# A change to a kernel

A Trainium2 kernel in raw Bass. Each change is traced through the code before it is run; then its result is given, and at the end why.

## The inputs

From the reference program:

~~~python
kernel_name = 'mk_hybrid_d1_jaxref_r8_02cb15'
~~~

The reference program's inputs, by name, type and shape:

~~~text
L0_attn_a_x: float32 [2, 1024, 256]
L0_attn_a_w_qkv: float32 [256, 288]
L0_attn_a_b_qkv: float32 [288]
L0_attn_a_w_fc: float32 [256, 256]
L0_attn_a_b_fc: float32 [256]
L0_attn_b_Wq: float32 [256, 256]
L0_attn_b_Wk: float32 [256, 256]
L0_attn_b_Wv: float32 [256, 256]
L0_attn_b_Wo: float32 [256, 256]
L0_ffn_w12: float32 [8, 256, 256]
L0_ffn_w3: float32 [8, 256, 128]
L0_ffn_router_w: float32 [8, 256]
L0_ffn_expert_bias: float32 [8]
L0_ffn_sw1: float32 [1024, 256]
L0_ffn_sw2: float32 [1024, 256]
L0_ffn_sw3: float32 [256, 1024]
~~~

## The kernel

This version passes the check below. Parts that the changes do not touch are left out, as marked.

~~~python
from contextlib import ExitStack
import numpy as np
import concourse.bass as bass
from concourse import mybir
F32 = mybir.dt.float32
F32R = mybir.dt.float32r
BF16 = mybir.dt.bfloat16
U16 = mybir.dt.uint16
U32 = mybir.dt.uint32
ACT = mybir.ActivationFunctionType
ALU = mybir.AluOpType
AX = mybir.AxisListType
NB, N, E = 2, 1024, 256
H, D = 16, 16
P = 128
T = NB * N
TT = T // P
CH = 512
NCH = T // CH
TC = CH // P
# ... lines 21 to 24 left out
HALF = QT // 2
# ... lines 26 to 30 left out
SPAIRS = (2 * T // P + NEXP) // 2
# ... lines 32 to 41 left out
ROUTE_BEHIND = {3: (0,), 4: (1,), 5: (2,), 6: (4, 5), 7: (6,), 13: (7,), 14: (8,), 15: (9,)}
FIND_BEHIND = {8: (0, 1, 2), 9: (3,), 10: (4,), 11: (5,), 12: (6,), 13: (7,)}
FIND = 10
UNIT_IN_ROUTED = 4
EXPERT_BEHIND = {12: 6, 14: 7}
COMBINE_BEHIND = [{18: 3, 19: 3, 20: 3, 21: 1, 22: 3, 23: 3, 24: 1, 25: 1, 26: 1, 27: 3, 28: 3, 29: 3, 30: 3, 31: 1},
                  {**{e: 3 for e in range(18, 28)}, 28: 2}]
STATS_BEHIND = {21: 0, 24: 1}
NORMAL_BEHIND = {25: 0, 26: 1}
TURNED = {27: 0, 28: 1}
ROOTS_BEHIND = 18
WIDTH = 3 * E
# ... lines 54 to 59 stand in the diff
FAR = -32768.0
GROUPS = [(0, 3), (3, 2), (5, 1)]
LOAD_BEHIND = [1, 9, 17]
SBANKS = 3
KM_BANKS = (0, 1, 2)
SU_BANKS = (3, 6, 7)
def score_units():
    units = []
    for qt in range(QT):
        if qt >= HALF:
            units += [(qt, 0, j, 1, CH, False) for j in range(4)]
        width = P * (qt % HALF + 1)
        share = min(4, CH // width)
# ... lines 73 to 78 stand in the diff
                ((0, 1),), ((1, 1),), ((4, 1),), ((2, 1),), ((5, 1), (7, 1)), ((6, 1),), ((3, 1),)]
LATER_BLOCKS = [((0, 0),), ((0, 1),), ((1, 0), (3, 0)), ((4, 1),), ((2, 0), (6, 1)), ((1, 1),), ((5, 1), (7, 1)), ((2, 1),), ((3, 1),)]
HALF_BLOCKS = 3
HALF_PIECES = 4 * HALF_BLOCKS
FIRST_PIECES = 4 * len(FIRST_BLOCKS)
RING_OF_BLOCKS = 4
def blocks(s):
    return LATER_BLOCKS if s else FIRST_BLOCKS
def spans(s, q):
    found, at = [], 0
    for kt, part in blocks(s)[q]:
        lo, hi = max(CH * part, P * kt), CH * (part + 1)
        found.append((kt, part, lo, hi, at))
        at += hi - lo
    return found
def width_of(s, q):
    return sum(hi - lo for _, _, lo, hi, _ in spans(s, q))
def diagonals(s, q):
    return [at for kt, _, lo, _, at in spans(s, q) if lo == P * kt]
def masked_blocks(s):
    return [q for q in range(len(blocks(s))) if diagonals(s, q)]
def last_of(s, part):
    return max((q, i) for q, block in enumerate(blocks(s)) for i, (_, a) in enumerate(block) if a == part)
def block_base(S):
    return len(LATER_BLOCKS) * S + (len(FIRST_BLOCKS) - len(LATER_BLOCKS)) * len(range(0, S, STEPS))
def piece_base(S):
    return 4 * block_base(S)
def place_of_block(i):
# ... lines 107 to 112 stand in the diff
    cost = np.array([share * width + P for _, _, _, share, width, _ in SU] + [4 * CH], float)
    through = np.cumsum(cost) / cost.sum()
    behind = [[] for _ in at]
    left = range(BEFORE_PIECES[l], len(SU))
    for i, u in enumerate(left):
        behind[(SECOND_AT[l] - 1) * i // len(left)].append((0, u))
    behind[SECOND_AT[l]] += [(1, 0), (0, NSU - 1)]
    for i in range(AHEAD[l]):
        behind[SECOND_AT[l] + (HALF_PIECES - SECOND_AT[l]) * i // AHEAD[l]].append((1, 1 + i))
    n = HALF_PIECES
    for u in range(1 + AHEAD[l], NSU):
        t = at[SECOND_AT[l]] + (SECOND_BY - at[SECOND_AT[l]]) * (u - AHEAD[l]) / (NSU - 1 - AHEAD[l])
        while at[n] < t - 1e-9:
            n += 1
        behind[n].append((1, u))
    for s in range(2, STEPS):
        for u, t in enumerate(s - 1 - lead + through):
            while at[n] < t - 1e-9 or u > 1 and n < FIRST_PIECES - 1:
# ... lines 131 to 145 left out
PBUFS = 6
# ... lines 147 to 152 left out
def qkv_index(l, c, m):
    return (l and NCH * len(QKV[0])) + QKV_ORDER[l].index((c, m))
PART_KINDS = [QKV[l][m][0] for l in range(2) for _ in range(NCH) for m in range(SPLIT[l])]
# ... lines 156 to 169 left out
def wait(eng, sem, count):
    if not isinstance(count, int) or count > 0:
        eng.wait_ge(sem, count)
# ... lines 173 to 178 left out
def program(nc, x, w_a, b_a, fc_a, b_fc, w_b, fc_b, w_units, router, ebias, iota, consts, slopes, krows, out):
# ... lines 180 to 185 left out
    inverses = nc.dram_tensor("inverses", (2 * STEPS, 2, 4, CH), F32).ap()
    k_parts = [nc.dram_tensor(f"k_parts{l}", (NB, 3, D, (1, H)[l], N), BF16).ap() for l in range(2)]
    rows = nc.dram_tensor("rows", (T, E), F32).ap()
    outs = nc.dram_tensor("outs", (SLOTS, E), F32).ap()
    rows_v = rows.rearrange("(t p) e -> p t e", p=P)
    outs_v = outs.rearrange("(i a p) e -> i p a e", a=2, p=P)
    with ExitStack() as ctx:
        def sb(name, shape, dt):
            return ctx.enter_context(nc.sbuf_tensor(name, shape, dt))
        def sem(name):
            return ctx.enter_context(nc.semaphore(name))
        xs = sb("xs", [P, TT, E], F32)
        st = sb("st", [P, TT, 6], F32)
        mv = sb("mv", [P, TT, 2], F32)
        ve = sb("ve", [P, TT], F32)
# ... lines 201 to 211 stand in the diff
        bias_fc = sb("bias_fc", [P, E], F32)
        rt_h, rt_l = (sb(f"rt_{n}", [P, KE, P], F32R) for n in "hl")
        ebb = sb("ebb", [P, NEXP], F32)
        steps_in = sb("steps_in", [P, NEXP + TT + 2 * SPAIRS + P + 1], F32)
        iota8, tile_starts, tile_nos = steps_in[:, 0:NEXP], steps_in[:, NEXP:NEXP + TT], steps_in[:, NEXP + TT:NEXP + TT + 2 * SPAIRS]
        columns, own_row = steps_in[:, NEXP + TT + 2 * SPAIRS:-1], steps_in[:, -1:]
        share = sb("share", [P, 2, TT], F32)
        posf = sb("posf", [P, 2, TT], F32)
        pos = sb("pos", [P, 2, TT], U32)
        pos_part = sb("pos_part", [P, 2, 2 * TT], U32)
        pos_partf = sb("pos_partf", [P, 2, 2 * TT], F32)
        source_f = sb("source_f", [P, 2 * SPAIRS], F32)
        source = sb("source", [P, 2 * SPAIRS], U32)
        tail = sb("tail", [P, 2 * SPAIRS, NEXP], F32)
        owner = sb("owner", [P, 2, 2 * SPAIRS], F32)
        offset = sb("offset", [P, 2 * SPAIRS], U32)
        mc = sb("mc", [P, 2, 4, QT], F32)
        mab = sb("mab", [P, 2, 2, 4, HALF], F32)
        nmx = sb("nmx", [32, 2, 3, P], BF16)
        nmr = sb("nmr", [32, P], F32)
        sums = sb("sums", [P, 2, 2, CH // 32], F32)
        kb = 1024
        size = [32 * kb, 32 * kb, 48 * kb, 32 * kb, 8 * kb, 4 * kb, 6 * kb]
        base = [((nc.sbuf_base + 63) // 64) * 64]
        for n in size:
            base.append(base[-1] + n)
        ctx.enter_context(nc.sbuf_tensor("arena", [P, base[-1] - nc.sbuf_base], mybir.dt.uint8))
        def region(r, plan):
            at, found = base[r], []
            for name, shape, dt in plan:
                found.append(nc.alloc_sbuf_tensor_at(name, shape, dt, offset=at))
                at += int(np.prod(shape[1:])) * (2 if dt == BF16 else 4)
            assert at <= base[r] + size[r], (name, at - base[r])
            return found
        (pt,) = region(0, [("pt", [P, 2, 4, N], F32)])
        xt_h, xt_l = region(0, [(f"xt_{n}", [P, KE, T], F32R) for n in "hl"])
        ot, inv = region(1, [("ot", [P, G // 2, T], F32), ("inv", [P, 2, N], F32)])
        yb, yr, hml = region(1, [("yb", [P, 2, CH], F32), ("yr", [P, 2, CH], F32), ("hml", [P, PBUFS, 3, CH], BF16)])
        (wexp_raw,) = region(1, [("wexp_raw", [P, NEXP * WIDTH], F32)])
        (wexp_l,) = region(1, [("wexp_l", [P, NEXP * WIDTH], F32R)])
        at = base[1] + 24 * kb
        sc, sel, eq0, eq1, top, idx = (
            nc.alloc_sbuf_tensor_at(n, [P, TT, NEXP], U32 if n == "idx" else F32, offset=at + 512 * m)
            for m, n in enumerate(("sc", "sel", "eq0", "eq1", "top", "idx")))
        rank, filled, cum, chosen, over = (nc.alloc_sbuf_tensor_at(n, [P, NEXP, TT], F32, offset=at + 3072 + 512 * m)
# ... lines 257 to 262 stand in the diff
        (wu_raw,) = region(2, [("wu_raw", [P, RING, 2, WIDTH], F32)])
        hf, sg = (nc.alloc_sbuf_tensor_at(n, [P, 2, CH], F32, offset=base[2] + (24 + 4 * m) * kb)
                  for m, n in enumerate(("hf", "sg")))
        hh, hl = (nc.alloc_sbuf_tensor_at(n, [P, 2, CH], F32R, offset=base[2] + (32 + 4 * m) * kb)
                  for m, n in enumerate(("hh", "hl")))
        rows_out = nc.alloc_sbuf_tensor_at("rows_out", [P, 3, 2, E], F32, offset=base[2] + 40 * kb)
        in_tile = nc.alloc_sbuf_tensor_at("in_tile", [P, 2 * TT, P], BF16, offset=base[2] + 40 * kb)
        xn2 = nc.alloc_sbuf_tensor_at("xn2", [P, 2, TC, E], F32, offset=base[2] + 40 * kb)
        back = nc.alloc_sbuf_tensor_at("back", [P, GBUFS, E], F32, offset=base[2] + 40 * kb)
        (vp,) = region(3, [("vp", [P, TT, H, 32], F32)])
        wexp_h, rx_h, rx_l = region(3, [("wexp_h", [P, NEXP * WIDTH], F32R), ("rx_h", [P, 2, KE, 2 * P], F32R),
                                        ("rx_l", [P, 2, KE, 2 * P], F32R)])
        at_tile = nc.alloc_sbuf_tensor_at("at_tile", [P, 2 * TT, 2, 2 * SPAIRS], BF16, offset=base[3] + 24 * kb)
        is_tile = nc.alloc_sbuf_tensor_at("is_tile", [P, 2 * TT, 2 * SPAIRS], BF16, offset=base[3] + 29 * kb)
        sg8 = nc.alloc_sbuf_tensor_at("sg8", [NEXP, NCH, CH], F32, offset=base[3] + 24 * kb)
# ... lines 278 to 283 left out
        st_ps = [ctx.enter_context(nc.psum_tensor(f"st_ps{n}", [P, N], F32)) for n in range(2)]
        o_ps = ctx.enter_context(nc.psum_tensor("o_ps", [P, N], F32))
        su_ps = [ctx.enter_context(nc.psum_tensor(f"su_ps{n}", [P, CH], F32)) for n in range(2)]
        bank = [st_ps[0][:, 0:CH], st_ps[0][:, CH:N], st_ps[1][:, 0:CH], st_ps[1][:, CH:N],
                o_ps[:, 0:CH], o_ps[:, CH:N], su_ps[0][:, :], su_ps[1][:, :]]
# ... lines 289 to 291 left out
        const_ready, w_split, ones_set = sem("const_ready"), sem("w_split"), sem("ones_set")
# ... lines 293 to 315 left out
        su_ready, su_used, mc_done, nm_step, nm_done = (sem(n) for n in ("su_ready", "su_used", "mc_done", "nm_step", "nm_done"))
# ... lines 317 to 331 left out
        def first_queries(rows, half):
            return qs[rows, 0, :, :].rearrange("p j n -> p (j n)")[:, 4 * CH * half:4 * CH * half + 4 * CH].rearrange("p (j n) -> p j n", j=4)
        def query_columns(s, rows, j, lo, hi):
            if s == 0:
                return first_queries(rows, lo // CH)[:, j, lo % CH:lo % CH + hi - lo]
            return qs[rows, s % SBANKS, j, lo:hi]
        def exponentials(S, q):
            own, at = divmod((block_base(S) + q) % RING_OF_BLOCKS, 2)
            return pt[:, own, :, CH * at:CH * at + CH]
# ... lines 341 to 352 left out
        def qkv_bank(n):
            first = NCH * len(QKV[0])
            return bank[4 + n % 4] if n < first else bank[(n - first) % 3]
        rank_bank, found_bank = (bank[2 * ((e + 1) % 2)] for e in (RANK_AT, FIND_AT))
        def tr_bank(p, c, k):
            if p == 2:
                return bank[KE * c + k], None
            i = KE * c + k
            if p % 2:
                return bank[i if c < 2 else (6 + k if c == 2 else 2 + k)], None
            return bank[i % 4], i - 4 if i >= 4 else None
# ... lines 364 to 379 left out
        def _(sp):
            for c in range(NCH):
                sp.dma_start(xs[:, TC * c:TC * c + TC, :], x_v[:, TC * c:TC * c + TC, :]).then_inc(x_in[c], 16)
                if c == 0:
                    sp.dma_start(cst[:, :, :], consts).then_inc(const_in, 16)
# ... lines 385 to 394 left out
            def send_parts(l, c):
                for m in range(SPLIT[l]):
# ... lines 397 to 403 left out
                    sp.dma_start(dst[rows * mt:rows * mt + rows, :, CH * late:CH * late + CH],
# ... lines 405 to 424 left out
            def load_gates():
                at = slice(ROWS + ALIBI + 3, ROWS + ALIBI + 3 + GATES)
                r = G % SBANKS
                sp.dma_start(ks[at, r, :, :].bitcast(U16), krows[ALIBI + 3:ALIBI + 3 + GATES, :].unsqueeze(1).to_broadcast([GATES, 4, N])).then_inc(gates_in, 16)
                sp.dma_start(qs[at, r, :, :].bitcast(U16), krows[ALIBI + 3 + GATES:, :].unsqueeze(1).to_broadcast([GATES, 4, N])).then_inc(gates_in, 16)
            def load_half(l, half):
# ... lines 431 to 433 left out
                cols = slice(CH * half, CH * half + CH)
# ... lines 435 to 454 left out
            def gather_sums(S, part):
                sp.wait_ge(ou_done, 2 * S + part + 1)
                sp.dma_start(sums[:, 0, part, :], ou[D * (1 - S % 2):P:32, CH * part:CH * part + CH]).then_inc(sums_in, 16)
            def spread_inverses(S, part):
# ... lines 459 to 463 left out
                for j in range(4):
                    row = 32 * j + D * (S % 2)
                    sp.dma_start(inv[row:row + D, S % 2, CH * part:CH * part + CH],
# ... lines 467 to 563 left out
        def _(pool):
            pool.memset(mhalf[:, :], -0.5).then_inc(ones_set, 1)
            pool.memset(zero[:, :], 0.0).then_inc(ones_set, 1)
            def rstds(p, first=0, end=NCH):
                for c in range(first, end):
                    t = slice(TC * c, TC * c + TC)
                    pool.wait_ge(ln_aggr, TT * p + TC * (c + 1))
                    pool.tensor_scalar(ve[:, t], mv[:, t, 1], EPS, None, ALU.add).then_inc(ln_var, 1)
# ... lines 572 to 581 left out
            def mask_exponentials(l, s):
                S = step_no(l, s)
                for i, q in enumerate(masked_blocks(s)):
                    if masks_after(l, s):
                        own = exponentials(S, q)
                        pool.wait_ge(p_ready, piece_base(S) + 4 * q + 4)
                        for at in diagonals(s, q):
                            block = own[:, :, at:at + P]
                            pool.affine_select(block, block, [[0, 4], [1, P]], ALU.is_ge, 0.0, base=0, channel_multiplier=-1).then_inc(masked, 1)
# ... lines 591 to 599 left out
                    elif s and i in DIVIDE_BEHIND:
                        divide(l, s - 1, DIVIDE_BEHIND.index(i))
# ... lines 602 to 612 left out
            def divide(l, s, part):
                b, g = divmod(s, G)
                n0 = N * b + CH * part
                half = slice(CH * part, CH * part + CH)
                pool.wait_ge(inv_in, 64 * (2 * step_no(l, s) + part + 1))
                own = ot[:, g // 2, n0:n0 + CH]
                if g % 2 == 0:
                    pool.tensor_tensor(own, ou[:, half], inv[:, 0, half], ALU.mult).then_inc(ot_done, 1)
                else:
# ... lines 622 to 624 left out
                    pool.tensor_tensor(own, own, ou[:, half], ALU.add).then_inc(ot_done, 1)
            def add_bias(first, end):
                pool.wait_ge(wfc_in, 32)
                for t in range(first, end):
                    pool.wait_ge(xn_done, t + 1)
                    pool.tensor_tensor(xs[:, t, :], xs[:, t, :], bias_fc[:, :], ALU.add).then_inc(bias_added, 1)
# ... lines 631 to 660 left out
            def gather(f):
                for b, count in enumerate(outs_count(SPAIRS * (f + 1))):
                    pool.wait_ge(outs_out[b], count)
                for n in range(2 * TT):
                    t, j = divmod(n, 2)
                    wait(pool, combined, 2 * TT * f + n - GBUFS + 1)
# ... lines 667 to 702 left out
        def _(pe):
            def transpose_chunk(p, c):
# ... lines 705 to 709 left out
                for k in range(KE):
# ... lines 711 to 713 left out
                    for t in range(TC):
                        last = pe.transpose(out_b[:, P * t:P * t + P], normal_rows(p, c)[:, t, P * k:P * k + P], ident)
                    last.then_inc(tr_done, 1)
            def qkv_group(l, c, m):
                kind, mt = QKV[l][m]
                tok = slice(CH * c, CH * c + CH)
# ... lines 720 to 727 left out
                if l == 0:
                    wait(pe, rest_done, n - 3)
# ... lines 730 to 743 left out
            def qkv_a():
                transpose_chunk(0, 0)
                for c in range(NCH):
# ... lines 747 to 757 left out
                    for t in range(TC):
                        last = pe.transpose(bank[4 + n % 4][:, 32 * t:32 * t + 32],
                                            yb[0:32, c % 2, P * t:P * t + P], ident[0:32, 0:32])
                    last.then_inc(vt_done, 1)
            def qkv_b():
                pe.wait_ge(w_split, 6)
                pe.wait_ge(h_done, FS)
                for c, m in QKV_ORDER[1]:
                    if c >= 2 and m == 0:
                        pe.wait_ge(xtl_done, KE * (2 * NCH + c + 1))
                    qkv_group(1, c, m)
                    if (c, m) in TURN_BEHIND:
                        transpose_chunk(2, TURN_BEHIND[c, m])
                    for u in range(*UNITS_BEHIND_GROUP.get((c, m), (0, 0))):
                        query_major(1, 0, u)
                    if (c, m) == FIRST_BEHIND:
                        transpose_half(1, 0)
# ... lines 775 to 781 stand in the diff
                    if l == 0 and s == G:
                        pe.wait_ge(keys_in[1], 16 * (len(GROUPS) + 1))
                if s == 0 and u in (0, FIRST_HALF):
                    pe.wait_ge(half_in[u // FIRST_HALF], 16 * (2 * len(GROUPS) * (l + 1) + l))
                if s == 0 and u == 0:
                    pe.wait_ge(keys_in[0], 16 * (l + 1))
                    if l:
                        pe.wait_ge(xtl_done, KE * (2 * NCH + NCH))
                if l == 0 and s == 0 and u in (1, 2):
                    pe.wait_ge(rest_done, split_index(0, NCH - 1, u) + 1)
                out_b = bank[SU_BANKS[n % len(SU_BANKS)]]
                wait(pe, su_used, n - len(SU_BANKS) + 1)
                rows = ROWS + l * ALIBI
                for a in range(share):
# ... lines 796 to 803 stand in the diff
                S = step_no(l, 0)
                if half:
                    pe.wait_ge(mc_done, S + 1)
                else:
                    pe.wait_ge(su_used, unit_base(S) + FIRST_HALF)
                if l == 0 and half == 0:
                    pe.wait_ge(vc_done, NCH)
                if l and half == 0:
                    pe.wait_ge(xtl_done, KE * (2 * NCH + NCH))
                pe.transpose(bank[4 + half][0:16, 0:P], mab[:, 1, half, :, :].rearrange("p j t -> p (j t)"), ident).then_inc(turned_half, 1)
            def transpose_maxima(l, s):
                S = step_no(l, s)
                n = unit_base(S) + NSU - 1
                pe.wait_ge(mc_done, S + 1)
                pe.wait_ge(su_used, n - len(SU_BANKS) + 1)
                pe.transpose(bank[SU_BANKS[n % len(SU_BANKS)]][0:32, 0:P], mc[:, S % 2, :, :].rearrange("p j t -> p (j t)"), ident).then_inc(su_ready, 1)
            def key_major(l, s, q, j):
# ... lines 821 to 827 left out
                wait(pe, p_ready, n - len(KM_BANKS) + 1)
                rows = ROWS + l * ALIBI + 3 + gated_step(l, s) * GATES
                out_b = bank[KM_BANKS[n % len(KM_BANKS)]]
                for kt, part, lo, hi, at in spans(s, q):
                    diagonal = lo == P * kt and not masks_after(l, s)
                    last = pe.matmul(out_b[:, at:at + hi - lo], key_stack(l, s)(j)[0:rows, P * kt:P * kt + P],
                                     query_columns(s, slice(0, rows), j, lo, hi), start=True, stop=not diagonal)
                    if diagonal:
                        last = pe.matmul(out_b[:, at:at + P], identb, mask_k, start=False, stop=True)
                last.then_inc(st_ready, 1)
            def values(l, s, q):
# ... lines 839 to 843 left out
                for i, (kt, part, lo, hi, at) in enumerate(spans(s, q)):
                    if kt == 0:
                        wait(pe, ou_done, 2 * S - 1 + part)
                    for j in range(4):
                        last = pe.matmul(o_ps[32 * j:32 * j + 32, lo:hi], vp[:, QT * b + kt, 4 * g + j if l else 4 * (g % 2), :],
                                         exponentials(S, q)[:, j, at:at + hi - lo], start=kt == 0, stop=(q, i) == last_of(s, part))
                last.then_inc(pv_done, 1)
            def attention(l):
# ... lines 852 to 859 left out
                for n in range(piece_base(STEPS)):
# ... lines 861 to 869 left out
                    for ahead, u in UNITS_BEHIND[l][n]:
                        if u < len(SU):
# ... lines 872 to 880 left out
            def output_projection(l, tt):
                n, t = divmod(TT * l + tt, 2)
                if tt == 0:
                    pe.wait_ge(wfc_in, 16 * (l + 2))
                    pe.wait_ge(su_used, unit_base(STEPS * (l + 1)))
# ... lines 886 to 889 left out
                for i in range(G // 2):
                    last = pe.matmul(bank[6 + n % 2][:, E * t:E * t + E], ot[:, i, P * tt:P * tt + P], wfc[:, i, :],
# ... lines 892 to 894 left out
            def route(f, c):
# ... lines 896 to 899 left out
                tok = slice(CH * c, CH * c + CH)
                split_product(pe, bank[4 + c], [(rt_h[:, k, :], rt_l[:, k, :], xt_h[:, k, tok], xt_l[:, k, tok])
                                                for k in range(KE)]).then_inc(rt_done, 1)
            def transpose_scores(f):
                pe.wait_ge(sig_done, NCH * (f + 1))
                for t in range(TT):
                    last = pe.transpose(bank[6][:, NEXP * t:NEXP * t + NEXP], sg8[:, t // TC, P * (t % TC):P * (t % TC) + P], ident[0:NEXP, 0:NEXP])
# ... lines 907 to 930 left out
            def up(f, e):
# ... lines 932 to 934 left out
                _, r = unit_turn(f, m)
                tok = slice(CH * c, CH * c + CH)
# ... lines 937 to 940 left out
                wait(pe, h_done, s - 1)
# ... lines 942 to 951 left out
                for a, ready in enumerate((g_ready, u_ready)):
                    split_product(pe, bank[2 * (e % 2) + a], [
                        (wu[:, r, 0, E * a + P * k:E * a + P * k + P], wu[:, r, 1, E * a + P * k:E * a + P * k + P],
                         xt_h[:, k, tok], xt_l[:, k, tok]) for k in range(KE)]).then_inc(ready, 1)
            def down(f, e):
                s = FS * f + e
                u, c = ITEMS[e]
                _, r = unit_turn(f, unit_of(e))
# ... lines 960 to 968 left out
                for t in range(TC):
                    ts = slice(P * t, P * t + P)
                    out_b = bank[4 + 2 * (c % 2) + t // 2][:, E * (t % 2):E * (t % 2) + E]
# ... lines 972 to 979 left out
            def count_ranks(f):
# ... lines 981 to 983 left out
                pe.matmul(rank_bank[:, 0:TT * NEXP], before_it, taken, start=True, stop=True)
                pe.matmul(rank_bank[:, TT * NEXP:2 * TT * NEXP], all_ones, taken, start=True, stop=True).then_inc(rank_done, 1)
# ... lines 986 to 992 left out
            def routed(f):
                at = {}
                def turn_rows(i):
# ... lines 996 to 1001 left out
                    for a in range(2):
                        for k in range(KE):
                            last = pe.transpose(bank[n % 2][:, 2 * P * k + P * a:2 * P * k + P * a + P],
                                                rows_in[:, n % RPAIRS, a, P * k:P * k + P], ident)
                    last.then_inc(rtr_done, 1)
                def up_rows(i):
# ... lines 1008 to 1012 left out
                    _, (at[2 * i], at[2 * i + 1]) = nc.values_load_multi_w_load_instructions(
                        offset[0:1, 2 * i:2 * i + 2], [mybir.EngineType.PE], min_val=0, max_val=WIDTH * (NEXP - 1),
                        skip_runtime_bounds_check_because="VectorE takes the minimum with the last expert's place", bass_reorder=False)
                    pe.wait_ge(rxl_done, n + 1)
                    wait(pe, rh_done, n - 1)
                    for a in range(2):
                        ts = slice(P * a, P * a + P)
                        w = at[2 * i + a]
                        last = split_product(pe, bank[2 + n % 2][:, E * a:E * a + E], [
# ... lines 1022 to 1024 left out
                def turn_hidden(i):
# ... lines 1026 to 1031 left out
                    for a in range(2):
                        last = pe.transpose(bank[4 + n % 2][:, P * a:P * a + P], rh[:, n % 2, a, :], ident)
                    last.then_inc(rht_done, 1)
                def down_rows(i):
# ... lines 1036 to 1041 left out
                    for a in range(2):
                        ts = slice(P * a, P * a + P)
                        w = at.pop(2 * i + a)
                        last = split_product(pe, bank[6 + n % 2][:, E * a:E * a + E], [
# ... lines 1046 to 1074 left out
            pe.wait_ge(const_ready, 3)
# ... lines 1076 to 1085 left out
        def _(act):
            def x_hi(p, c):
                for k in range(KE):
                    n = KE * (NCH * p + c) + k
                    act.wait_ge(tr_done, n + 1)
                    act.copy(xt_h[:, k, CH * c:CH * c + CH], tr_bank(p, c, k)[0]).then_inc(xth_done, 1)
            def qkv(l):
# ... lines 1093 to 1095 left out
                for c, m in QKV_ORDER[l]:
# ... lines 1097 to 1099 left out
                    src = qkv_bank(n)
                    if kind == "v":
                        act.wait_ge(vp_set, 1)
                        tt = TC * c + 2 * mt
                        values = src.rearrange("p (t g o m) -> p t g o m", t=2, o=2, m=4 * D)
                        for t in range(2):
                            for odd in range(2):
                                dst = vp[:, tt + t, :, D * odd:D * odd + D].rearrange("p (g o j) d -> p g o j d", o=2, j=4)
                                last = act.copy(dst[:, :, odd, :, :],
                                                values[:, t, :, odd, :].rearrange("p g (j d) -> p g j d", d=D))
                        last.then_inc(values_taken, 1)
                    else:
                        y = split_index(l, c, m)
                        bias = {"bias": bias_a[:, m:m + 1]} if l == 0 else {}
                        wait(act, parts_out[y % PBUFS], 16 * (y // PBUFS))
                        act.activation(hml[:, y % PBUFS, part_slot(y, 0), :], src, ACT.Identity, **bias).then_inc(high_done, 1)
                        if kind == "kv":
                            wait(act, vt_done, c - 1)
                            act.activation(yb[0:32, c % 2, :], src[0:32, :], ACT.Identity, bias=bias_a[0:32, m:m + 1]).then_inc(kv_copied, 1)
# ... lines 1119 to 1127 left out
            def middle(y):
                act.wait_ge(rest_done, y + 1)
                act.copy(hml[:, y % PBUFS, 1, :], yr[:, y % 2, :]).then_inc(mid_done, 1)
# ... lines 1131 to 1144 left out
            def attention(l):
                def take_output(S, part):
                    act.wait_ge(pv_done, block_base(S) + 1 + last_of(S % STEPS, part)[0])
                    wait(act, ot_done, 2 * S + part - 1)
                    act.copy(ou[:, CH * part:CH * part + CH], o_ps[:, CH * part:CH * part + CH]).then_inc(ou_done, 1)
                for s in range(STEPS):
                    S = step_no(l, s)
                    for n in range(4 * len(blocks(s))):
# ... lines 1153 to 1155 left out
                        wait(act, pv_done, block_base(S) + q - RING_OF_BLOCKS + 1)
                        act.activation(exponentials(S, q)[:, j, 0:width_of(s, q)], bank[KM_BANKS[i % len(KM_BANKS)]][:, 0:width_of(s, q)], ACT.Exp,
                                       scale=1 / np.sqrt(D)).then_inc(p_ready, 1)
                        if 1 <= s < STEPS - 2 and n in LOAD_BEHIND:
                            load_stack(l, s + 2, LOAD_BEHIND.index(n))
# ... lines 1161 to 1165 left out
            def route(f, first, end):
                for c in range(first, end):
                    act.wait_ge(rt_done, NCH * f + c + 1)
                    act.activation(sg8[:, c, :], bank[4 + c][0:NEXP, :], ACT.Sigmoid).then_inc(sig_done, 1)
            def gate(f, e):
                s = FS * f + e
                act.wait_ge(g_ready, s + 1)
                wait(act, h_done, s - 1)
                act.activation(sg[:, e % 2, :], bank[2 * (e % 2)], ACT.Silu).then_inc(silu_done, 1)
                if f == 0 and e in TURNED:
                    x_hi(2, TURNED[e])
            def high(f, e):
                s = FS * f + e
                act.wait_ge(h_done, s + 1)
                wait(act, down_done, s - 1)
                act.copy(hh[:, e % 2, :], hf[:, e % 2, :]).then_inc(hh_done, 1)
# ... lines 1182 to 1195 left out
            def routed(f):
                def rows_high(i):
                    n = SPAIRS * f + i
                    act.wait_ge(rtr_done, n + 1)
                    wait(act, rup_done, n - 1)
                    act.copy(rx_h[:, n % 2, :, :].rearrange("p k m -> p (k m)"), bank[n % 2]).then_inc(rxh_done, 1)
                def gate_rows(i):
                    n = SPAIRS * f + i
                    act.wait_ge(rup_done, n + 1)
                    wait(act, rh_done, n - 1)
                    act.activation(rsg[:, n % 2, :, :], bank[2 + n % 2].rearrange("p (a g m) -> p a g m", a=2, g=2)[:, :, 0, :],
                                   ACT.Silu).then_inc(rsilu_done, 1)
                def hidden_high(i):
                    n = SPAIRS * f + i
                    act.wait_ge(rht_done, n + 1)
                    wait(act, rdown_done, n - 1)
                    act.copy(rh_h[:, n % 2, :], bank[4 + n % 2][:, 0:2 * P]).then_inc(rhh_done, 1)
                def take_rows(i):
                    n = SPAIRS * f + i
                    act.wait_ge(rdown_done, n + 1)
                    wait(act, outs_out[n % 3], 16 * (n // 3))
                    act.copy(rows_out[:, n % 3, :, :].rearrange("p a e -> p (a e)"), bank[6 + n % 2]).then_inc(ry_done, 1)
# ... lines 1218 to 1234 left out
            def unit_high(f, n):
                turn, r = unit_turn(f, n)
                act.wait_ge(unit_in[r], 16 * (turn + 1))
                act.copy(wu[:, r, 0, :], wu_raw[:, r, 1, :]).then_inc(unit_high_done, 1)
            def expert_high(f, e):
                cols = slice(WIDTH * e, WIDTH * e + WIDTH)
                act.wait_ge(wexp_in[e], 16 * (f + 1))
                act.copy(wexp_h[:, cols], wexp_raw[:, cols]).then_inc(exp_high_done, 1)
            def unit_item(f, e):
                gate(f, e)
                high(f, e)
                if e in EXPERT_BEHIND:
                    expert_high(f, EXPERT_BEHIND[e])
                if e % 2 and RING <= (e + 3) // 2 < 2 * SHARED and e != 2 * SHARED - 1:
                    unit_high(f, (e + 3) // 2)
            def feed_forward(f):
                for e in range(OPENING, 2 * SHARED):
                    unit_item(f, e)
                routed(f)
                for e in range(2 * SHARED, FS):
                    unit_item(f, e)
            act.wait_ge(ones_set, 2)
# ... lines 1257 to 1263 stand in the diff
            act.copy(wp_h[:, :, 0:3 * P], wraw[:, :, 0:3 * P]).then_inc(w_split, 1)
            act.wait_ge(bias_in, 16)
            for l in range(2):
                qkv(l)
                attention(l)
                between(l)
                feed_forward(l)
        @block.vector
        def _(dve):
            def stats(p, c):
                if p == 0:
# ... lines 1275 to 1285 left out
            def normalise(p, c):
                dve.wait_ge(ln_rstd, NCH * p + c + 1)
                if p % 2 == 0 or c < 2:
                    wait(dve, tr_done, KE * (NCH * p + c - 1))
# ... lines 1290 to 1293 left out
            def lows(p, c):
                for k in range(KE):
                    n = KE * (NCH * p + c) + k
                    dve.wait_ge(xth_done, n + 1)
                    dve.tensor_tensor(xt_l[:, k, CH * c:CH * c + CH], tr_bank(p, c, k)[0],
                                      xt_h[:, k, CH * c:CH * c + CH].bitcast(F32), ALU.subtract).then_inc(xtl_done, 1)
            def split(l, c, m):
                y = split_index(l, c, m)
                src, high = qkv_bank(qkv_index(l, c, m)), hml[:, y % PBUFS, part_slot(y, 0), :]
# ... lines 1303 to 1305 left out
                wait(dve, parts_done, y - 1)
                if l == 0:
                    dve.scalar_tensor_tensor(yr[:, y % 2, :], src, bias_a[:, m:m + 1], high, ALU.add, ALU.subtract).then_inc(rest_done, 1)
                else:
                    dve.tensor_tensor(yr[:, y % 2, :], src, high, ALU.subtract).then_inc(rest_done, 1)
            def take_values(c):
                n = qkv_index(0, c, 0)
                dve.wait_ge(vt_done, c + 1)
                src = bank[4 + n % 4][:, 0:32 * TC].rearrange("p (t m) -> p t m", m=32)[:, :, D:32]
                dve.tensor_copy(vp[:, TC * c:TC * c + TC, 0, 0:D], src)
                dve.tensor_copy(vp[:, TC * c:TC * c + TC, 4, D:32], src).then_inc(vc_done, 1)
# ... lines 1317 to 1368 left out
                maxima(1, 0, 6, FIRST_HALF + 1)
                half_parts(1, 0)
                maxima(1, 0, FIRST_HALF + 1, 14)
                split(1, 3, 0)
                maxima(1, 0, 14, 17)
                split(1, 3, 1)
                maxima(1, 0, 17, 20)
                split(1, 3, 2)
                maxima(1, 0, 20, 23)
                split(1, 3, 3)
                maxima(1, 0, 23, NSU - 1)
            def maxima(l, s, first, end):
# ... lines 1381 to 1387 stand in the diff
                if s == 0 and qt < HALF:
                    to = mab[:, 1, 0, j0:j0 + share, qt]
                elif qt < HALF:
# ... lines 1391 to 1398 stand in the diff
                dve.scalar_tensor_tensor(nmr[rows, :], src, -1.0, nmx[rows, a, 0, :], ALU.mult, ALU.subtract).then_inc(taken, 1)
                dve.wait_ge(taken, count)
                dve.tensor_copy(nmx[rows, a, 1, :], nmr[rows, :]).then_inc(nm_step, 1)
                dve.wait_ge(nm_step, 2 * done)
                dve.tensor_tensor(nmx[rows, a, 2, :], nmr[rows, :], nmx[rows, a, 1, :], ALU.subtract).then_inc(nm_done, 1)
            def half_parts(l, half):
                S = step_no(l, 0)
                if half:
                    dve.wait_ge(su_used, unit_base(S) + NSU - 1)
                    dve.tensor_tensor(mab[:, 1, 1, :, :], mab[:, 0, 0, :, :], mab[:, 0, 1, :, :], ALU.max).then_inc(mc_done, 1)
                    maximum(l, 1, 0)
                dve.wait_ge(turned_half, 2 * l + half + 1)
                negative_parts(bank[4 + half][0:16, 0:P], slice(0, 16), half, half_taken, 2 * l + half + 1, maxima_count(l, 0, half))
            def maxima_parts(l, s):
                S = step_no(l, s)
                n = unit_base(S) + NSU - 1
                a = S % 2
                dve.wait_ge(su_used, n)
                dve.tensor_tensor(mc[:, a, :, HALF:QT], mab[:, a, 0, :, :], mab[:, a, 1, :, :], ALU.max).then_inc(mc_done, 1)
                dve.wait_ge(su_ready, n + 1)
                negative_parts(bank[SU_BANKS[n % len(SU_BANKS)]][0:32, 0:P], slice(0, 32), a, su_used, n + 1, maxima_count(l, s, 0))
# ... lines 1420 to 1422 left out
            def divide_last(l, part):
                n0 = N * (NB - 1) + CH * part
                half = slice(CH * part, CH * part + CH)
# ... lines 1426 to 1428 left out
                own = ot[:, G // 2 - 1, n0:n0 + CH]
                dve.tensor_tensor(ou[:, half], ou[:, half], inv[:, 1, half], ALU.mult).then_inc(odd_done, 1)
                dve.wait_ge(odd_done, 2 * l + part + 1)
                dve.tensor_tensor(own, own, ou[:, half], ALU.add).then_inc(ot_done, 1)
# ... lines 1433 to 1448 left out
            def add_projection(l, q):
# ... lines 1450 to 1454 left out
                dve.tensor_tensor(pair, bank[6 + n % 2], pair, ALU.add).then_inc(fc_added, 1)
            def between(l):
# ... lines 1457 to 1485 left out
                dve.tensor_copy(sc[:, :, :].rearrange("p t e -> p (t e)"), bank[6][:, 0:TT * NEXP]).then_inc(rt_used, 1)
            def route(f, stage):
# ... lines 1488 to 1495 left out
                if stage == 0:
                    dve.wait_ge(router_in, 32)
                    dve.wait_ge(rt_used, f + 1)
                    dve.tensor_tensor(sel[:, :, :], sc[:, :, :], each(ebb[:, :]), ALU.add).then_inc(rt_step, 1)
# ... lines 1500 to 1507 left out
                if stage == 2:
# ... lines 1509 to 1514 left out
                    dve.tensor_tensor(by_token(chosen[:, :, :]), eq0[:, :, :], eq1[:, :, :], ALU.add).then_inc(rt_step, 1)
# ... lines 1516 to 1520 left out
                if stage == 4:
                    dve.wait_ge(rank_used, f + 1)
                    dve.tensor_tensor_scan(cum[:, :, :].rearrange("p e t -> p (e t)"), all_ones, filled[:, :, :].rearrange("p e t -> p (e t)"),
                                           0.0, ALU.mult, ALU.add).then_inc(rt_step, 1)
                    dve.tensor_reduce(few[:, 0, :], filled[:, :, :], AX.X, ALU.add).then_inc(rt_step, 1)
# ... lines 1526 to 1530 left out
                if stage == 5:
                    dve.wait_ge(rt_step, done)
                    dve.tensor_reduce(few[:, 2, :], over[:, :, :], AX.X, ALU.add).then_inc(rt_step, 1)
                    dve.tensor_tensor(cum[:, :, :], cum[:, :, :], filled[:, :, :], ALU.subtract).then_inc(rt_step, 1)
                    dve.wait_ge(rt_step, done + 2)
                    dve.tensor_tensor_scan(few[:, 3, :], all_ones[:, 0:NEXP], few[:, 2, :], 0.0, ALU.mult, ALU.add).then_inc(rt_step, 1)
                    dve.tensor_tensor(cum[:, :, :], cum[:, :, :], rank[:, :, :], ALU.add).then_inc(rt_step, 1)
# ... lines 1538 to 1542 left out
                    dve.tensor_tensor(cum[:, :, :], cum[:, :, :], few[:, 5, :].unsqueeze(2).to_broadcast([P, NEXP, TT]), ALU.add).then_inc(rt_step, 1)
                done += 7
                if stage == 6:
# ... lines 1546 to 1549 left out
                    dve.tensor_reduce(posf[:, 0, :], sel[:, :, :], AX.X, ALU.add).then_inc(rt_step, 1)
                    dve.tensor_reduce(posf[:, 1, :], top[:, :, :], AX.X, ALU.add).then_inc(rt_step, 1)
# ... lines 1552 to 1554 left out
                if stage == 7:
# ... lines 1556 to 1558 left out
                    dve.tensor_reduce(ssum[:, 0, :], eq0[:, :, :], AX.X, ALU.add).then_inc(rt_step, 1)
                    dve.tensor_reduce(ssum[:, 1, :], eq1[:, :, :], AX.X, ALU.add).then_inc(rt_step, 1)
                done += 4
                if stage == 8:
# ... lines 1563 to 1565 left out
                    dve.tensor_reduce(owner[:, 0, :], tail[:, :, :], AX.X, ALU.add).then_inc(rt_step, 1)
# ... lines 1567 to 1569 left out
                    dve.tensor_copy(offset[:, :], owner[:, 1, :]).then_inc(owner_done, 1)
                done += 3
                if stage == 9:
                    dve.wait_ge(rt_step, done)
                    dve.tensor_tensor(ssum[:, 2, :], ssum[:, 0, :], ssum[:, 1, :], ALU.add).then_inc(rt_step, 1)
                    dve.wait_ge(rt_step, done + 1)
                    dve.tensor_scalar(ssum[:, 3, :], ssum[:, 2, :], 1e-9, None, ALU.add).then_inc(rt_step, 1)
# ... lines 1577 to 1579 left out
                    dve.tensor_tensor(share[:, :, :], ssum[:, 0:2, :], ssum[:, 2, :].unsqueeze(1).to_broadcast([P, 2, TT]), ALU.mult).then_inc(rt_step, 1)
            def hidden(f, e):
# ... lines 1582 to 1585 left out
                wait(dve, hl_done, s - 1)
                dve.tensor_tensor(hf[:, a, :], bank[2 * a + 1], sg[:, a, :], ALU.mult).then_inc(h_done, 1)
# ... lines 1588 to 1591 left out
            def find(f, stage):
# ... lines 1593 to 1606 left out
                if stage in (2, 3, 5, 6):
                    quarter = (2, 3, 5, 6).index(stage)
# ... lines 1609 to 1622 left out
                if stage == 7:
# ... lines 1624 to 1626 left out
                    dve.scalar_tensor_tensor(source_f[:, :], found_bank[:, 2 * SPAIRS:4 * SPAIRS], float(P), source_f[:, :],
                                             ALU.mult, ALU.add).then_inc(found_used, 1)
                    dve.wait_ge(found_used, f + 1)
                    dve.tensor_copy(source[:, :], source_f[:, :]).then_inc(source_done, 1)
            def unit_low(f, n):
                _, r = unit_turn(f, n)
# ... lines 1633 to 1650 left out
            def add_shared(f, c):
# ... lines 1652 to 1654 left out
                for half in range(2):
# ... lines 1656 to 1661 left out
                    dve.tensor_tensor(rows, bank[4 + 2 * r + half], rows, ALU.add).then_inc(shared_added, 1)
            def combine(f, n):
# ... lines 1664 to 1670 left out
                wait(dve, combined, m)
                dve.scalar_tensor_tensor(xs[:, t, :], back[:, n % GBUFS, :], share[:, j, t:t + 1], xs[:, t, :], ALU.mult, ALU.add).then_inc(combined, 1)
            def routed(f):
                def rows_low(i):
                    n = SPAIRS * f + i
                    dve.wait_ge(rxh_done, n + 1)
                    wait(dve, rup_done, n - 1)
                    high = rx_h[:, n % 2, :, :].rearrange("p k m -> p (k m)").bitcast(F32)
                    dve.tensor_tensor(rx_l[:, n % 2, :, :].rearrange("p k m -> p (k m)"), bank[n % 2], high, ALU.subtract).then_inc(rxl_done, 1)
                def gated(i):
                    n = SPAIRS * f + i
                    dve.wait_ge(rsilu_done, n + 1)
                    wait(dve, rht_done, n - 1)
                    dve.tensor_tensor(rh[:, n % 2, :, :], bank[2 + n % 2].rearrange("p (a g m) -> p a g m", a=2, g=2)[:, :, 1, :],
                                      rsg[:, n % 2, :, :], ALU.mult).then_inc(rh_done, 1)
                def hidden_low(i):
                    n = SPAIRS * f + i
                    dve.wait_ge(rhh_done, n + 1)
                    wait(dve, rdown_done, n - 1)
                    dve.tensor_tensor(rh_l[:, n % 2, :], bank[4 + n % 2][:, 0:2 * P], rh_h[:, n % 2, :].bitcast(F32), ALU.subtract).then_inc(rhl_done, 1)
# ... lines 1691 to 1701 left out
            def feed_forward(f):
# ... lines 1703 to 1706 left out
                for e in range(2 * SHARED, FS):
# ... lines 1708 to 1712 left out
                    for _ in range(COMBINE_BEHIND[f].get(e, 0)):
# ... lines 1714 to 1719 left out
            qkv_b()
            attention(1)
            between(1)
            feed_forward(1)
            add_shared(1, 2)
            add_shared(1, 3)
def parts_of(a):
    found = []
    for _ in range(3):
        bits = a.astype(np.float32).view(np.uint32) & 0xFFFF0000
        found.append((bits >> 16).astype(np.uint16))
        a = a - bits.view(np.float32)
# ... lines 1732 to 1743 stand in the diff
    n = np.arange(N, dtype=np.float32)
    high = parts_of(np.floor(n / 8) * 8)[0]
    low = parts_of(n % 8)[0]
    one = parts_of(np.ones(N, np.float32))[0]
    group = np.arange(N) // (N // GATES)
    keys = (group == np.arange(GATES)[:, None]).astype(np.float32)
    queries_behind = np.where(np.arange(GATES)[:, None] > group, np.float32(FAR), np.float32(0))
    krows = np.concatenate([np.stack([high] * 3 + [low] * 3 + [one] * 3), parts_of(keys)[0], parts_of(queries_behind)[0]])
    counts = np.concatenate([np.arange(NEXP), P * np.arange(TT), np.arange(2 * SPAIRS), np.arange(P)]).astype(np.float32)
    iota = np.concatenate([np.broadcast_to(counts, (P, len(counts))), p[:, None].astype(np.float32)], 1)
    return c, slopes, krows, iota
def kernel(**inputs):
    import concourse.bacc as bacc
    from concourse.bass_utils import run_bass_kernel_spmd
    def get(name):
        return np.asarray(inputs["L0_" + name])
# ... lines 1760 to 1762 left out
    w_a = np.concatenate([w_qkv[:, E:], w_qkv[:, :P - 2 * D], by_dim(w_qkv[:, :E])], 1)
    b_a = np.concatenate([b_qkv[E:], b_qkv[:P - 2 * D], by_dim(b_qkv[:E])]).reshape(3, P).T
# ... lines 1765 to 1767 left out
    w_b = np.concatenate([by_dim(get("attn_b_Wq").T), by_dim(get("attn_b_Wk").T), get("attn_b_Wv").T], 1)
    router = np.zeros((E, P), np.float32)
    router[:, :NEXP] = get("ffn_router_w").T
    def unit_weights(gate, upw, down):
        def rows(w):
            return w.T.reshape(KE, P, P).transpose(1, 0, 2).reshape(P, E)
        return np.concatenate([rows(gate), rows(upw), down.T], 1)
    def expert_weights(w12, w3):
        return np.concatenate([w12.T.reshape(KE, P, E).transpose(1, 0, 2).reshape(P, KE * E), w3.T], 1)
# ... lines 1777 to 1780 left out
    arrays = {
        "x": get("attn_a_x"), "w_a": w_a, "b_a": b_a, "fc_a": fc_a, "b_fc": get("attn_a_b_fc"), "w_b": w_b, "fc_b": fc_b,
        "w_units": np.stack(units), "router": router, "ebias": get("ffn_expert_bias"), "iota": iota,
# ... lines 1784 to 1786 left out
    arrays = {f"{k}_dram": np.ascontiguousarray(v) for k, v in arrays.items()}
# ... lines 1788 to 1792 left out
~~~

## The check

Each version is built for the chip and then run in the instruction-level simulator with its race detector on. The run must end, and the outputs must be finite and agree with the reference within bounds. A version can fail by a data race, a semaphore race, a deadlock, NaN or inf, wrong values, a read of memory that it has not written, or a refusal by the build. The simulator fills memory that was never written with NaN and refuses most reads of bytes that still belong to an earlier tile. The race detector takes semaphore waits and drains, with what follows from them, as order. Queue order serves between TensorE's matmuls and transposes, except in the row-tile case below; on another engine it does not order a compute instruction's write after an earlier compute instruction's read, whatever the distance. It also counts as data races, when nothing orders them, two engines on one PSUM bank and 32-partition quadrant, reads included; two matmuls from different row tiles of one tiling mode into one bank and quadrant; and two Pool instructions in which different Q7 cores both read or both write the same 16 partitions, the cores being counted from each operand's start partition. A wait on an engine's compute instruction covers its earlier compute instructions. Most reads of SBUF or PSUM bytes last written under another tensor's name are refused, padding included.

## Change 1, to the kernel above

~~~diff
--- before.py
+++ after.py
@@ -54,6 +54,7 @@
 ROUTE = 2 * TT + 32
 EPS = 1e-5
 NEG = -1e30
+LEAST = -3e38
 ROWS = 96
 ALIBI = 6
 GATES = 16
@@ -73,6 +74,9 @@
         units += [(qt, qt // HALF, j, share, width, True) for j in range(0, 4, share)]
     return units
 SU = score_units()
+def by_matmul(u):
+    _, _, _, share, _, diagonal = SU[u]
+    return diagonal and share > 1
 NSU = len(SU) + 1
 FIRST_HALF = sum(qt < HALF for qt, *_ in SU)
 FIRST_BLOCKS = [((0, 0),), ((1, 0), (3, 0)), ((2, 0),),
@@ -107,6 +111,12 @@
     return next((s, i - block_base(s)) for s in reversed(range(STEPS)) if i >= block_base(s))
 def unit_base(S):
     return NSU * S - len(range(0, S, STEPS))
+ADDED = [u for u in range(len(SU)) if SU[u][5] and not by_matmul(u)]
+def added_before(S, u):
+    at = ADDED.index(u) - 2
+    if at >= 0:
+        return unit_base(S) + ADDED[at] + 1
+    return unit_base(S - 1) + ADDED[at] + 1 if S else 0
 def units_behind_pieces(l, lead):
     work = [np.array([width_of(s, n // 4) + P for n in range(4 * len(blocks(s)))], float) for s in range(STEPS)]
     at = np.concatenate([s + np.cumsum(w) / w.sum() for s, w in enumerate(work)])
@@ -201,11 +211,11 @@
         rstd = sb("rstd", [P, TT], F32)
         zero = sb("zero", [P, 1], F32)
         mhalf = sb("mhalf", [P, TC], F32)
-        cst = sb("cst", [P, 5, P], F32)
-        before_it, all_ones = cst[:, 3, :], cst[:, 4, :]
-        ident = cst[:, 0, :]
+        cst = sb("cst", [P, 8, P], F32)
+        later_keys = cst[:, 0:4, :].rearrange("p a m -> p (a m)")
+        ident, before_it, all_ones = cst[:, 4, :], cst[:, 6, :], cst[:, 7, :]
         cstb = sb("cstb", [P, 3, P], BF16)
-        identb, mask_q, mask_k = cstb[:, 0, :], cstb[:, 1, :], cstb[:, 2, :]
+        mask_q, identb, mask_k = cstb[:, 0, :], cstb[:, 1, :], cstb[:, 2, :]
         bias_a = sb("bias_a", [P, 3], F32)
         wp_h, wp_l = (sb(f"wp_{n}", [P, KE, 768], F32R) for n in "hl")
         wfc = sb("wfc", [P, G // 2, E], F32)
@@ -257,6 +267,7 @@
                                          for m, n in enumerate(("rank", "filled", "cum", "chosen", "over")))
         idf, ssum = (nc.alloc_sbuf_tensor_at(n, shape, F32, offset=at + 5632 + 256 * m)
                      for m, (n, shape) in enumerate((("idf", [P, TT, 2]), ("ssum", [P, 4, TT]))))
+        unread = [nc.alloc_sbuf_tensor_at(f"unread{n}", [P, CH], F32, offset=base[1] + (28 + 2 * n) * kb) for n in range(2)]
         few = nc.alloc_sbuf_tensor_at("few", [P, 6, NEXP], F32, offset=at + 6144)
         qs, ks = region(2, [(f"{n}s", [P, SBANKS, 4, N], BF16) for n in "qk"])
         (wu,) = region(2, [("wu", [P, RING, 2, WIDTH], F32R)])
@@ -775,7 +786,7 @@
             def key_stack(l, s):
                 return (lambda j: ks[:, s // G, 0, :]) if l == 0 else (lambda j: ks[:, s % SBANKS, j, :])
             def query_major(l, s, u):
-                qt, half, j0, share, width, diagonal = SU[u]
+                qt, half, j0, share, width, _ = SU[u]
                 n = unit_base(step_no(l, s)) + u
                 if s and u == 0:
                     pe.wait_ge(stk_in[s % SBANKS], stk_count(l, s))
@@ -796,8 +807,8 @@
                     c0 = a * width
                     last = pe.matmul(out_b[:, c0:c0 + width], query_columns(s, slice(0, rows), j0 + a, P * qt, P * qt + P),
                                      key_stack(l, s)(j0 + a)[0:rows, CH * half:CH * half + width],
-                                     start=True, stop=not diagonal)
-                    if diagonal:
+                                     start=True, stop=not by_matmul(u))
+                    if by_matmul(u):
                         last = pe.matmul(out_b[:, c0 + width - P:c0 + width], identb, mask_q, start=False, stop=True)
                 last.then_inc(su_ready, 1)
             def transpose_half(l, half):
@@ -1257,7 +1268,7 @@
             act.activation(vp[:, :, 0:H // 2, :].rearrange("p t (o j) d -> p t o j d", o=2)[:, :, :, 0, :],
                            mhalf[:, 0:1].unsqueeze(2).unsqueeze(3).to_broadcast([P, TT, 2, 32]), ACT.Identity, scale=-2.0).then_inc(ones_set, 1)
             act.wait_ge(const_in, 16)
-            act.copy(cstb[:, :, :], cst[:, 0:3, :]).then_inc(const_ready, 1)
+            act.copy(cstb[:, :, :], cst[:, 3:6, :]).then_inc(const_ready, 1)
             act.wait_ge(const_ready, 1)
             act.copy(mc[:, 0, 0, 0:1], cst[:, 0, 0:1]).then_inc(const_ready, 2)
             act.wait_ge(wraw_in, 16)
@@ -1381,7 +1392,7 @@
                 for u in range(first, end):
                     maximum(l, s, u)
             def maximum(l, s, u):
-                qt, half, j0, share, width, _ = SU[u]
+                qt, half, j0, share, width, diagonal = SU[u]
                 S = step_no(l, s)
                 n = unit_base(S) + u
                 dve.wait_ge(su_ready, n + 1)
@@ -1391,8 +1402,12 @@
                     to = mc[:, S % 2, j0:j0 + share, qt]
                 else:
                     to = mab[:, S % 2, half, j0:j0 + share, qt - HALF]
-                dve.tensor_reduce(to, bank[SU_BANKS[n % len(SU_BANKS)]][:, 0:share * width].rearrange("p (j k) -> p j k", j=share),
-                                  AX.X, ALU.max).then_inc(su_used, 1)
+                src = bank[SU_BANKS[n % len(SU_BANKS)]][:, 0:share * width]
+                if diagonal and not by_matmul(u):
+                    wait(dve, su_used, added_before(S, u))
+                    dve.tensor_tensor_reduce(unread[ADDED.index(u) % 2][:, 0:width], src, later_keys[:, CH - width:CH], 1.0, LEAST, ALU.add, ALU.max, to).then_inc(su_used, 1)
+                else:
+                    dve.tensor_reduce(to, src.rearrange("p (j k) -> p j k", j=share), AX.X, ALU.max).then_inc(su_used, 1)
             def negative_parts(src, rows, a, taken, count, done):
                 dve.tensor_scalar(nmx[rows, a, 0, :], src, -1.0, None, ALU.mult).then_inc(nm_step, 1)
                 dve.wait_ge(nm_step, 2 * done - 1)
@@ -1732,12 +1747,12 @@
     return found
 def shape_constants():
     p = np.arange(P)
-    c = np.zeros((P, 5, P), np.float32)
-    c[p, 0, p] = 1
-    c[:, 1, :] = np.where(p[None, :] > p[:, None], NEG, 0)
-    c[:, 2, :] = np.where(p[:, None] > p[None, :], NEG, 0)
-    c[:, 3, :] = p[:, None] < p[None, :]
-    c[:, 4, :] = 1
+    c = np.zeros((P, 8, P), np.float32)
+    c[:, 3, :] = np.where(p[None, :] > p[:, None], NEG, 0)
+    c[p, 4, p] = 1
+    c[:, 5, :] = np.where(p[:, None] > p[None, :], NEG, 0)
+    c[:, 6, :] = p[:, None] < p[None, :]
+    c[:, 7, :] = 1
     slope = (0.5 ** (np.arange(1, H + 1, dtype=np.float32) * 8.0 / H)).astype(np.float32)
     s = np.stack(parts_of(4 * slope) * 2)
     slopes = np.ascontiguousarray(np.broadcast_to(s[:, :, None], (ALIBI, H, N)))
~~~

### Trace

1. Hunks in order.
 - `LEAST = -3e38` is added.
 - `by_matmul(u)` is diagonal with `share > 1`.
 - `ADDED` and `added_before` compute a count on `su_used`.
 - `cst` goes from 5 to 8 planes. `later_keys` is planes 0..3; `ident`, `before_it`, `all_ones` become planes 4, 6, 7. In `cstb`, `mask_q` and `identb` swap.
 - `unread` is two F32 [P, 512] tensors at `base[1]` + 28 and + 30 KiB.
 - `query_major` issues the mask matmul only for `by_matmul(u)`.
 - ACT copies `cst[:, 3:6, :]` to `cstb`.
 - `maximum` gains a wait on `su_used` and a `tensor_tensor_reduce` for the other diagonal units.
 - `shape_constants` fills the 8 planes.

2. Constant planes. The fill puts mask_q in 3, the identity in 4, mask_k in 5, `before_it` in 6 and ones in 7. `cst[:, 3:6, :]` gives `cstb` the order mask_q, identity, mask_k, and the names read `mask_q, identb, mask_k`. The F32 names use 4, 6 and 7. The tiny copy `cst[:, 0, 0:1]` into `mc` now carries 0 instead of 1; it lies at a place that a maximum later writes, as before. All indices agree.

3. Which units change? N = 1024 and P = 128 give QT = 8, HALF = 4. Widths are 128, 256, 384, 512, so `min(4, CH // width)` gives share 4, 2, 1, 1. `ADDED` therefore holds qt in 2, 3, 6, 7 with j = 0..3: 16 units of width 384 or 512, always share 1. Non-diagonal units have share 1 as well but fail the `diagonal` test and keep the plain reduce.

4. Values. `later_keys[:, CH - width:CH]` for width 384 is columns 128..511: two zero planes, then mask_q over the last 128. For width 512 it is three zero planes, then mask_q. The old matmul put `mask_q` at `c0 + width - P`, the same last 128 columns. Row p keeps columns up to p and gets -1e30 beyond, so the real score always wins the max. A start of -3e38 is finite in fp32 and below everything. Scale 1.0, add, then max give the former maximum. `stop=not by_matmul(u)` closes the single matmul, and `last` is set for `then_inc(su_ready, 1)`.

5. Operand rules. `src` is in PSUM and `later_keys` in SBUF, so only one tensor input comes from PSUM, which the Trainium skill's PSUM page requires. The output is fp32 SBUF. `to` is `mc[:, S % 2, j0:j0 + 1, qt]` or its `mab` counterpart, shape [P, 1], which fits an accumulator. The shapes [P, width] agree for output and inputs. Every operand starts at partition 0, and with just one SBUF tensor input the quadrant hang condition cannot arise. The call's exact signature is not printed; the argument order (out, in0, in1, scale, initial value, op0, op1, accumulator) is consistent with its values.

6. Does DVE read `later_keys` after the DMA? SP loads `cst` with `const_in`; ACT waits `const_in` 16 and raises `const_ready`; PE waits `const_ready` 3; DVE waits `su_ready` n + 1 from PE. The chain orders that read.

7. Space. Printed per-partition tensors with the new `cst` (4096): xs 16384, st 384, mv 128, ve 64, rstd 64, zero 4, mhalf 16, cstb 768, bias_a 12, wp 12288, wfc 2048, bias_fc 1024, rt 2048, ebb 32, steps_in 772 (NEXP 8, SPAIRS 20), share/posf/pos 384, pos_part pair 512, source pair 320, tail 1280, owner 320, offset 160, mc 256, mab 256, nmx 1536, nmr 512, sums 256. The sum is 45924, or 46016 with each rounded to 32. The arena is 162 KiB = 165888. The total is 211904 against about 212,800: about 900 bytes remain, if allocation begins at 0. It fits, narrowly.

8. Which bytes does `unread` share? Region 1 spans 32 KiB, so 28..32 is inside. `ot` 16 KiB plus `inv` 8 KiB end at 24. `yb` 4, `yr` 4 and `hml` 18 KiB end at 26. `wexp_raw` and `wexp_l` end at 24. The routing tensors begin at 24 KiB: `cum`, `chosen`, `over` at + 4096..5632, `idf`, `ssum` up to 6144, `few` at 6144. So `unread0` covers cum through ssum and `unread1` covers `few`. None is live through attention. `unread` itself is never read.

9. Layer 0 to layer 1: can the first `unread` write of layer 1 race with routing reads of layer 0? `added_before` points at step STEPS - 1, which precedes routing, so that wait does not close it. But PE at layer 1, unit 0 waits `xtl_done, KE * (2 * NCH + NCH)`, raised by DVE in `lows(2, c)` from the residual rows of the new layer, and DVE then waits `su_ready` from PE. A wait on a DVE instruction covers its earlier ones, and PE's own reads of `chosen` precede in its queue. Routing in layer 1 waits for `rt_used` and `rt_step`, increments after the attention's last `su_used` instructions, and writes `chosen`, `cum`, `ssum` under their own names before the printed reads. Some writers of `over` and `few` are in unprinted lines.

10. Reuse of the two slots. `ADDED.index(u) % 2` picks the slot. For index 5, `added_before` gives unit_base(S) + ADDED[3] + 1, the count right after the same slot's preceding write. For index 0 at S > 0, at = -2 gives ADDED[14] of step S - 1, slot 0; index 1 gives ADDED[15], slot 1; index 15 takes ADDED[13]. Sixteen is even, so parity carries over steps. At S = 0, indices 0 and 1 give 0 and `wait` skips it.

11. Is the count right? Maximum u of step S raises `su_used` to unit_base(S) + u + 1. Step s = 0 has no transpose unit, and `unit_base` subtracts one for each such step; other steps end with the increment in `negative_parts`. `half_parts` issues `maximum(l, 1, 0)` only after unit NSU - 2 of step 0, so order holds. DVE waits only on its own earlier increments, so no cycle is added, and the sole incrementer stays DVE.

12. Weighing. No fault follows from the printed lines. The riskiest access is the `unread` write over routing bytes and over its own earlier contents, closed by `xtl_done` with `su_ready` and by `wait(dve, su_used, added_before(S, u))`. The remaining doubt is the narrow space and the builder's form of `tensor_tensor_reduce`. The forecast is a pass.

Verdict before the run: it passes the check (chance of passing: 77 in 100).

### Result

The version passed the check. It also gave the right result on a Trainium2 chip.

## Why change 1 passed

A near version failed with a data race:

~~~text
RaceCondition: Single-core race (core 0)
WRITE(unread_72) without proper synchronization with prior op WRITE(unread_72) which is DVE instruction #80, but this WRITE is only synchronized with DVE instructions through #78.
Prior Instruction I-14934 : DVE TENSOR_TENSOR_REDUCE_ADD_MAX wait:S[su_ready]>=4 out=[dt.float32@unread_72_set:[[512, 128], [1, 384]], dt.float32@mab_set+34:[[64, 128], [4, 1]]] in=[dt.float32@st_ps1_set+512:[[1024, 128], [1, 384]], dt.float32@cst_set+128:[[1024, 128], [1, 384]], -300000000000000000000000000000000000000, 1] isa_opcode=174 verify=True op_name=TENSOR_TENSOR_REDUCE_ADD_MAX rd1_en=True subdim=0 shape=CustomDveShape.TTSS imm2=0.0 row=1 perf_max=0 stateful=False 
[cut]
~~~

From that version to this one:

~~~diff
--- before.py
+++ after.py
@@ -112,4 +112,10 @@
 def unit_base(S):
     return NSU * S - len(range(0, S, STEPS))
+ADDED = [u for u in range(len(SU)) if SU[u][5] and not by_matmul(u)]
+def added_before(S, u):
+    at = ADDED.index(u) - 2
+    if at >= 0:
+        return unit_base(S) + ADDED[at] + 1
+    return unit_base(S - 1) + ADDED[at] + 1 if S else 0
 def units_behind_pieces(l, lead):
     work = [np.array([width_of(s, n // 4) + P for n in range(4 * len(blocks(s)))], float) for s in range(STEPS)]
@@ -262,5 +268,5 @@
         idf, ssum = (nc.alloc_sbuf_tensor_at(n, shape, F32, offset=at + 5632 + 256 * m)
                      for m, (n, shape) in enumerate((("idf", [P, TT, 2]), ("ssum", [P, 4, TT]))))
-        unread = nc.alloc_sbuf_tensor_at("unread", [P, CH], F32, offset=base[1] + 28 * kb)
+        unread = [nc.alloc_sbuf_tensor_at(f"unread{n}", [P, CH], F32, offset=base[1] + (28 + 2 * n) * kb) for n in range(2)]
         few = nc.alloc_sbuf_tensor_at("few", [P, 6, NEXP], F32, offset=at + 6144)
         qs, ks = region(2, [(f"{n}s", [P, SBANKS, 4, N], BF16) for n in "qk"])
@@ -1399,5 +1405,6 @@
                 src = bank[SU_BANKS[n % len(SU_BANKS)]][:, 0:share * width]
                 if diagonal and not by_matmul(u):
-                    dve.tensor_tensor_reduce(unread[:, 0:width], src, later_keys[:, CH - width:CH], 1.0, LEAST, ALU.add, ALU.max, to).then_inc(su_used, 1)
+                    wait(dve, su_used, added_before(S, u))
+                    dve.tensor_tensor_reduce(unread[ADDED.index(u) % 2][:, 0:width], src, later_keys[:, CH - width:CH], 1.0, LEAST, ALU.add, ALU.max, to).then_inc(su_used, 1)
                 else:
                     dve.tensor_reduce(to, src.rearrange("p (j k) -> p j k", j=share), AX.X, ALU.max).then_inc(su_used, 1)
~~~

The easiest place to break is the throwaway output. Each share-1 diagonal unit writes `unread`, which nothing reads, so no consumer orders one write after another.

The near version had one `unread`. The prior write I-14934 waits `su_ready`>=4, which is unit 3, the first entry of `ADDED` at S = 0: output offset 34 is `mab[:, 1, 0, 0, 2]`. The later write is likely unit 4. PE issues unit 4 after `wait(pe, su_used, n - len(SU_BANKS) + 1)`, here 2, so its `su_ready` proves only units 0 and 1 done. That matches the message: the earlier write is #80, the sync reaches #78.

Two slots alone would not suffice: unit 5 shares unit 3's slot, yet its `su_ready` proves only units through 2. The line that closes it is `wait(dve, su_used, added_before(S, u))`: unit 5 waits for 4, the increment of unit 3. At index 0 or 1 of a later step it names `ADDED[14]` or `ADDED[15]` of step S - 1, in the same slot because 16 is even.

The rule comes from the message: two DVE writes to the same bytes need proper synchronization, a wait or an explicit drain; queue order was not accepted. Two slots let the wait lie one masked unit further back.

The trace in hindsight. The forecast was right. Step 10 decided it, with step 11's count: index 5 waits for index 3, index 0 for `ADDED[14]`, index 15 for `ADDED[13]`; all recount correctly. Step 2 is false in "now carries 0 instead of 1": the old column `cst[:, 0, 0:1]` of the identity held 1 in partition 0 only and 0 elsewhere; now all are 0, which is harmless. The space total recounts to 45924, then 211904, leaving about 900.

Step 9 leaned on left-out lines for where routing and `lows(2, c)` stand in the queues. Step 5 inferred the signature, and step 7 assumed a start at 0; the pass settles the build doubts. The trace did not show that bank reuse alone orders too little, which is why the wait is needed.

To carry over. When a DVE instruction gains a dummy output in a shared scratch tensor, check that each write waits on the previous write to the same slot, counting how far back existing semaphores reach and following the slot parity across steps.
